# A change to a kernel

A Trainium2 kernel in raw Bass. Each change is traced through the code before it is run; then its result is given, and at the end why.

## The inputs

From the reference program:

~~~python
kernel_name = 'mk_sandwich_d1_jaxref_r2_9a5a61'
~~~

The reference program's inputs, by name, type and shape:

~~~text
L0_attn_x: float32 [2, 4096, 512]
L0_attn_w_qkv: float32 [1536, 512]
L0_attn_w_proj: float32 [512, 512]
L0_attn_b_proj: float32 [512]
L0_ffn_Wq: float32 [512, 512]
L0_ffn_Wk: float32 [512, 512]
L0_ffn_Wv: float32 [512, 512]
L0_ffn_Wqa: float32 [512, 64]
L0_ffn_Wqb: float32 [64, 512]
L0_ffn_Wka: float32 [512, 64]
L0_ffn_Wkb: float32 [64, 512]
L0_ffn_Wg1a: float32 [512, 16]
L0_ffn_Wg1b: float32 [16, 512]
L0_ffn_bg1: float32 [512]
L0_ffn_Wg2a: float32 [512, 16]
L0_ffn_Wg2b: float32 [16, 512]
L0_ffn_bg2: float32 [512]
L0_ffn_We: float32 [512, 4]
L0_ffn_Wga: float32 [512, 64]
L0_ffn_Wgb: float32 [64, 512]
L0_ffn_norm_w: float32 [64]
L0_ffn_Wo: float32 [512, 512]
~~~

## The kernel

This version passes the check below. Parts that the changes do not touch are left out, as marked.

~~~python
import concourse.bass as bass
from concourse import mybir
from contextlib import ExitStack
BATCH, SEQ, C = 2, 4096, 512
P = 128
KT = C // P
TILES = SEQ // P
GT = 4
GROUPS = TILES // GT
H1, D1 = 16, 32
H2, D2 = 8, 64
PAIRS = H2 // 2
NEXP = 4
REGION = 13060
PATHS = 1 + NEXP
# ... lines 16 to 31 left out
for _name, _n in (("ident", P), ("causal", P), ("centred", P), ("halves", 2), ("blocks", P),
                  ("score", NEXP), ("one_rows", 1),
# ... lines 34 to 37 left out
L_COLS = 2 * P + NEXP
def sandwich_kernel(nc, x_d, wqkv_d, wproj_d, bproj_d, wb_d, wl_d, ws_d, wo_d, nw_d, consts_d, out_d):
# ... lines 40 to 49 left out
    with ExitStack() as ctx:
        def sb(name, *shape, dt=f32):
            return ctx.enter_context(nc.sbuf_tensor(name, [P, *shape], dt))
# ... lines 53 to 108 left out
        v, vm = cut(2, C), cut(NEXP, C)
# ... lines 110 to 116 left out
        state0, statex = cut(PAIRS, P, own=1), cut(PAIRS, NEXP * D2, own=1)
        carry0, carryx = cut(PAIRS, P, own=1), cut(PAIRS, NEXP * D2, own=1)
        osum, osq = cut(C, own=1), cut(C, own=1)
# ... lines 120 to 147 left out
        lnv = sb("lnv", 3, 1)
        rstd = sb("rstd", 3, 1)
        lnv1, rstd1 = sb("lnv1", 1), sb("rstd1", 1)
        st1, mv1 = sb("st1", 6), sb("mv1", 2)
        ones = sb("ones", 1)
        lmax, ldiff, lexp, lsum, rr, rq = sb("lmax", 1), sb("ldiff", 4), sb("lexp", 4), sb("lsum", 1), sb("rr", 1), sb("rq", 1)
        lscore, lab, m4, hm = sb("lscore", 4), sb("lab", 1), sb("m4", 2, 4), sb("hm", NEXP, 2, dt=f16)
        kmax, ksum, krec, kfac = sb("kmax", H2), sb("ksum", H2), sb("krec", H2), sb("kfac", H2)
        oms, oln, ors = sb("oms", H2), sb("oln", H2), sb("ors", H2)
        psum = ctx.enter_context(nc.psum_tensor("psum", [P, 8, 512], f32))
        bank = [psum[:, i, :] for i in range(8)]
        bank16 = [x.bitcast(f16) for x in bank]
        sems = {}
        def S(name):
            if name not in sems:
                sems[name] = ctx.enter_context(nc.semaphore(name))
            return sems[name]
        CREDITS = {
# ... lines 166 to 179 stand in the diff
                S(name)
        def cur(n):
            return n + 2
        def prev(n):
            return n + 1
        def loads(n, p):
            return (n - p) * 8 + 16
        def wait_alone(eng, sem, value):
            eng.wait_ge(sem, value)
            eng.nop(nofuse=True)
        def whole(ap):
            return ap.rearrange("p a b -> p (a b)")
        def batches(eng):
            return eng.Fori(0, BATCH)
        block = ctx.enter_context(nc.Block())
        @block.sync
        def _(sp):
            def load_tile(u, slot):
# ... lines 198 to 210 left out
            with batches(sp) as b:
                g0 = b * GROUPS
                wait_alone(sp, S("x1_ok"), b * TILES + 1)
# ... lines 214 to 216 left out
                wait_alone(sp, S("xf_ok"), cur(g0 * GT))
                load_tile((g0 + 1) * GT, 0)
                with sp.Fori(b * GROUPS, b * GROUPS + GROUPS - 2) as g:
                    for t in range(1, GT + 1):
                        wait_alone(sp, S("xf_ok"), cur(g * GT + t))
                        load_tile(g * GT + t + GT, t % GT)
                for t in range(1, GT):
                    wait_alone(sp, S("xf_ok"), cur((g0 + GROUPS - 2) * GT + t))
# ... lines 225 to 229 left out
                for p in range(2):
                    wait_alone(sp, S("x1_ok"), j0 * 2 + 2 + p)
                    wait_alone(sp, S("qz_ok"), j0 * 2 + 2 + p)
                    load(j0 + 1, p)
                with sp.Fori(b * (TILES // 2) + 2, b * (TILES // 2) + TILES // 2) as j:
                    for p in range(2):
                        wait_alone(sp, S("x1_ok"), j * 2 + p)
                        wait_alone(sp, S("qz_ok"), j * 2 + p)
                        load(j, p)
                        store(j - 2, p)
                for p in range(2):
                    store(j0 + TILES // 2 - 2, p)
            for p in range(2):
                wait_alone(sp, S(f"out{p}"), BATCH * (TILES // 2 * 16) + 1)
        @block.tensor
        def _(pe):
            mm = nc.tensor.matmul
            for name in CREDITS["tensor"]:
                pe.sem_inc(S(name), 1)
            pe.wait_ge(S("setup"), 1)
            def mm3(out, lhs, rhs, start, stop):
                mm(out, lhs(0), rhs(0), start=start, stop=False)
                mm(out, lhs(0), rhs(1), start=False, stop=False)
                return mm(out, lhs(1), rhs(0), start=False, stop=stop)
# ... lines 254 to 262 stand in the diff
            def y_mm(n):
                pe.wait_ge(S("qz_ok"), cur(n))
                mm(bank[0], ones16[:, :], bias16[:, :], start=True, stop=False)
                for g in range(KT):
                    last = mm3(bank[0], lambda x: qz16[:, x, g, :], lambda x: mix[:, x, g, :], False, g == KT - 1)
                last.then_inc(S("y_pe"), 1)
            def xn_transpose(n, again):
                pe.wait_ge(S("xn_ok"), cur(n))
                if again:
                    pe.wait_ge(S("osum_ok"), n)
                    pe.wait_ge(S("out_ok"), n - 1)
                for g in range(KT):
                    for part in range(2):
                        at = (part * KT + g) * P
                        last = nc.tensor.transpose(bank16[7][:, at:at + P], xn[:, part, g * P:(g + 1) * P], ident16[:, :])
                last.then_inc(S("t_pe"), 1)
            def low_rank(n):
                pe.wait_ge(S("xnT_ok"), cur(n))
                for part in range(2):
                    for g in range(KT):
                        last = mm3(bank[7][:, part * P:(part + 1) * P], lambda x: wl[:, x, g, part * P:(part + 1) * P],
                            lambda x: xnT[:, x, g, :], g == 0, g == KT - 1)
                last.then_inc(S("low_pe"), 1)
            def route(n):
                pe.wait_ge(S("am1_ok"), prev(n))
                for g in range(KT):
                    last = mm3(bank[2][:, 0:NEXP], lambda x: xnT[:, x, g, :], lambda x: wl[:, x, g, 2 * P:],
                               g == 0, g == KT - 1)
                last.then_inc(S("route_pe"), 1)
            def label_bc(n):
                pe.wait_ge(S("labi_ok"), cur(n))
                pe.wait_ge(S("low_ok"), cur(n))
                mm(bank[7][:, 2 * P:3 * P], ones16[:, :], lab_i[:, :], start=True, stop=True).then_inc(S("rx_pe"), 1)
            def second(out, which, k):
                if which == 1:
                    return mm(out, low[:, 1, :], ws[:, 0, k, :], start=True, stop=True)
                mm(out, low[:, which, :], ws[:, 0, k, :], start=True, stop=False)
                return mm(out, low[:, which, :], ws[:, 1, k, :], start=False, stop=True)
            def gates(n):
                pe.wait_ge(S("low_ok"), cur(n))
                pe.wait_ge(S("am1_ok"), prev(n))
                pe.wait_ge(S("am2_ok"), prev(n))
                for k, which in ((0, 1), (1, 1), (2, 0)):
                    last = second(bank[4 + k], which, k)
                last.then_inc(S("g_pe"), 1)
            def wide(n, where, w0, done):
                for g in range(KT):
                    last = mm3(bank[where], lambda x: xnT[:, x, g, :], lambda x: wb[:, x, g, w0:w0 + C], g == 0, g == KT - 1)
                last.then_inc(S(done), 1)
            def project_v(n):
# ... lines 313 to 326 stand in the diff
                pe.wait_ge(S("ls_ok"), cur(n))
                second(bank[4], 2, 3).then_inc(S("q2_pe"), 1)
            def project_q1(n):
                pe.wait_ge(S("ls_ok"), cur(n))
                wide(n, 5, 0, "q1_pe")
# ... lines 332 to 343 stand in the diff
            def half_sums(n):
                pe.wait_ge(S("e1_ok"), cur(n))
                for pr in range(PAIRS):
                    f = slice(pr * P, (pr + 1) * P)
                    for x in range(2):
                        mm(bank[1][:, pr * 10:pr * 10 + 2], ls16[:, x, 0, f], halves16[:, :], start=(x == 0), stop=(x == 1))
                    for x in range(2):
                        last = mm(bank[1][:, pr * 10 + 2:pr * 10 + 10], ls16[:, x, 1, f],
                                  hm[:, :, :].rearrange("p e h -> p (e h)"), start=(x == 0), stop=(x == 1))
                last.then_inc(S("sum_pe"), 1)
            def transposes(n):
                pe.wait_ge(S("sil_ok"), cur(n))
                for src, where, ready in ((q1g, 5, "q1g_ok"), (k1g, 2, "k1g_ok"), (q2g, 4, "q2g_ok"), (k2g, 6, "k2g_ok")):
                    pe.wait_ge(S(ready), cur(n))
                    for g in range(PAIRS):
                        last = nc.tensor.transpose(bank[where][:, g * P:(g + 1) * P], src[:, g * P:(g + 1) * P], ident)
                    last.then_inc(S("tr_pe"), 1)
            def scores(n, path):
# ... lines 362 to 369 left out
            def state_products(n, p, ahead):
                pe.wait_ge(S("vm_ok"), cur(n))
                pe.wait_ge(S("exs_ok"), cur(n))
                for pr in range(PAIRS):
                    for odd in range(2):
                        h = 2 * pr + odd
                        mm(psum[odd * D2:odd * D2 + D2, 1, pr * D2:(pr + 1) * D2],
                           k1g[:, h * D2:(h + 1) * D2], v[:, p, h * D2:(h + 1) * D2], start=True, stop=True)
                pe.wait_ge(S("e2_ok"), cur(n))
                if ahead:
                    pe.wait_ge(S("x1_ok"), cur(n + 1))
                for pr in range(PAIRS):
                    for odd in range(2):
                        h = 2 * pr + odd
                        last = mm(psum[odd * D2:odd * D2 + D2, 3 * (pr // 2), (pr % 2) * 256:(pr % 2) * 256 + 256],
                                  k2g[:, h * D2:(h + 1) * D2], vm[:, :, h * D2:(h + 1) * D2], start=True, stop=True)
                last.then_inc(S("u_pe"), 1)
            by_row = bank[7].rearrange("p (f o r d) -> p f o r d", f=2, o=2, r=2)
            def inter(n, front):
# ... lines 389 to 398 stand in the diff
                        for odd in range(2):
# ... lines 400 to 406 stand in the diff
                    pe.wait_ge(S("same_ok"), cur(n + 1))
                for pr in range(PAIRS):
                    last = mm(by_row[:, pr // 2, :, pr % 2, :], q1T[:, pr, :], state0[:, pr, :].rearrange("p (o d) -> p o d", o=2),
                              start=(pr == 0), stop=False, skip_group_check=True)
                last.then_inc(S("inter_pe"), 1)
            def intra(n, p):
                pe.wait_ge(S("am_ok"), cur(n))
                for pr in range(PAIRS):
                    for odd in range(2):
                        h = 2 * pr + odd
                        last = mm(by_row[:, pr // 2, odd, pr % 2, :], am1[:, odd, pr, :], v[:, p, h * D2:(h + 1) * D2],
                                  start=False, stop=True, skip_group_check=True)
                last.then_inc(S("o_pe"), 1)
            def og_transpose(n, back):
                pe.wait_ge(S("og_ok"), cur(n))
                if back:
                    pe.wait_ge(S("osum_ok"), cur(n + 1))
                for g in range(KT):
                    for part in range(2):
                        at = (part * KT + g) * P
                        last = nc.tensor.transpose(bank16[7][:, at:at + P], og16[:, part, g * P:(g + 1) * P], ident16[:, :])
                last.then_inc(S("og_pe"), 1)
            def out_mm(n):
                pe.wait_ge(S("ogT_ok"), cur(n))
# ... lines 431 to 433 left out
            def step(n, p, front=True, back=True, tail=True, ahead=True):
                m, mp, t = n - 1, 1 - p, n - 2
                if front:
# ... lines 437 to 441 left out
                if back:
                    inter(m, front)
                    intra(m, mp)
                if front:
                    project_k2(n, back)
                    project_k(n, back)
                if ahead:
                    den(n + 1, mp, back=back)
                if front:
                    project_q1(n)
                if tail:
                    og_transpose(t, back)
                if front:
                    project_q2(n)
                    cumulate(n, back)
                if tail:
                    out_mm(t)
                if front:
# ... lines 460 to 462 left out
                if front:
# ... lines 464 to 466 left out
                if ahead:
                    xn_transpose(n + 1, back)
                if front:
                    scores(n, 1)
            with batches(pe) as b:
                def transpose4(g, p, t):
                    u = g * GT + t
                    pe.wait_ge(S("xn8_ok"), cur(u))
                    pe.wait_ge(S("xT4_full"), g * GT + max(t, 1))
                    for k in range(KT):
                        for part in range(2):
                            at = (part * KT + k) * P
                            last = nc.tensor.transpose(bank16[t % 2][:, at:at + P],
                                                       xn8[:, p * GT + t, part * C + k * P:part * C + (k + 1) * P], ident16[:, :])
                    last.then_inc(S("xT4_pe"), 1)
                def keys(g, p, t):
                    u = g * GT + t
                    pe.wait_ge(S("xT4_full"), cur(u))
                    pe.wait_ge(S("kl_ok"), prev(u))
# ... lines 486 to 497 left out
                def moments(g, p, t, first, final):
                    pe.wait_ge(S("kl_ok"), cur(g * GT + t))
# ... lines 500 to 519 left out
                pe.wait_ge(S("kacc_ok"), cur(b * TILES + TILES - 1))
# ... lines 521 to 537 left out
                den(n0, 0, ahead=False, back=False)
                pe.wait_ge(S("mix_ok"), b * 2 + 2)
                y_mm(n0)
                xn_transpose(n0, again=False)
                step(n0, 0, back=False, tail=False)
                step(n0 + 1, 1, tail=False)
# ... lines 544 to 548 left out
                step(n0 + TILES, 0, front=False, ahead=False)
                step(n0 + TILES + 1, 1, front=False, back=False, ahead=False)
        @block.scalar
        def _(act):
# ... lines 553 to 557 left out
            for k in range(KT):
                act.wait_ge(S(f"wqk{k}_in"), 16)
                ac(wqk[:, 0, k, :], w_in[:, k, :], ACT.Copy, scale=W_SCALE).then_inc(S("wqk_high"), 1)
# ... lines 561 to 566 left out
                ac(rstd[:, k, :], lnv[:, k, :], ACT.Exp, scale=-0.5).then_inc(S(f"rstd{k}"), 1)
            def to_cols(n, dst, where, k, done):
                act.wait_ge(S("tr_pe"), n * 4 + 2 + k)
                ac(dst.rearrange("p a b -> p (a b)"), bank[where], ACT.Copy).then_inc(S(done), 1)
            def ahead_centre(n, p):
                act.wait_ge(S(f"xb{p}_in"), loads(n, p))
                ac(junk[:, :], xb[:, p, :], ACT.Copy, scale=1.0 / C, accum_out=xmean[:, p, :]).then_inc(S("xmean_ok"), 1)
                act.wait_ge(S("xmean_ok"), n + 1)
                ac(xb[:, p, :], xb[:, p, :], ACT.Identity, bias=xmean[:, p, :], scale=-1.0).then_inc(S("xc_ok"), 1)
            def ahead_norm1(n):
                act.wait_ge(S("y_pe"), cur(n))
                rstd_of(n, 0, bank[0], eps_y)
            def ahead_norm2(n, p):
                act.wait_ge(S("x1_ok"), cur(n))
                rstd_of(n, 1, x1[:, p, :], zero_eps)
                act.wait_ge(S("rstd1"), n + 1)
                act.wait_ge(S("t_pe"), prev(n))
                ac(xn[:, 0], x1[:, p, :], ACT.Copy, scale=rstd[:, 1, :]).then_inc(S("xnh_ok"), 1)
            def ahead_full(n, p):
# ... lines 586 to 592 stand in the diff
            def ahead_z(n):
                act.wait_ge(S("den_pe"), cur(n))
                ac(bank[0], bank[0], ACT.Ln, bias=eps_z[:, :]).then_inc(S("zln_ok"), 1)
                act.wait_ge(S("zln_ok"), n + 1)
                ac(bank[0], bank[0], ACT.Exp, scale=-1.0).then_inc(S("z_ok"), 1)
            def front_low(n):
                act.wait_ge(S("low_pe"), cur(n))
                act.wait_ge(S("q2_pe"), prev(n))
                up, down = slice(0, LORA), slice(LORA, P)
                parts = bank[7][:, 0:2 * P].rearrange("p (x c) -> p x c", x=2)
                ac(low[up, 0:4:2, :], parts[up], ACT.Copy, scale=LOW_SCALE)
                ac(low[down, 1, :], parts[down, 0, :], ACT.Identity, bias=one_rows[down, :], scale=LOW_SCALE)
                ac(low[down, 3, :], parts[down, 1, :], ACT.Copy, scale=LOW_SCALE).then_inc(S("low1_ok"), 1)
            def front_label(n):
                act.wait_ge(S("lab_ok"), n + 1)
                act.wait_ge(S("rx_pe"), prev(n))
                ac(lab_i[:, :], ident16[:, :], ACT.Copy, scale=lab[:, :]).then_inc(S("labi_ok"), 1)
            def front_router(n):
                act.wait_ge(S("ldiff_ok"), cur(n))
                ac(lexp[:, :], ldiff[:, :], ACT.Exp, scale=1.0 / W_SCALE, accum_out=lsum[:, :]).then_inc(S("lexp_ok"), 1)
            def front_gates(n, part):
                if part == 1:
# ... lines 615 to 619 left out
                act.wait_ge(S("g_pe"), cur(n))
                act.wait_ge(S("ls_ok"), prev(n))
                ac(gch, psum[:, 4:7, :].rearrange("p a b -> p (a b)"), ACT.Abs).then_inc(S("abs_ok"), 1)
            def front_sig_high(n):
                act.wait_ge(S("ls_ok"), cur(n))
                ac(ls16[:, 0].rearrange("p a b -> p (a b)"), logsig[:, 0:2, :].rearrange("p a b -> p (a b)"), ACT.Copy,
# ... lines 626 to 628 left out
            def front_v(n, p):
                act.wait_ge(S("v_pe"), cur(n))
                ac(v[:, p, :], bank[1], ACT.Copy, scale=1.0 / W_SCALE).then_inc(S("v_ok"), 1)
# ... lines 632 to 634 left out
            def front_exps(n):
                act.wait_ge(S("cum1_pe"), cur(n))
                act.wait_ge(S("tr_pe"), n * 4 + 1)
                act.wait_ge(S("u_pe"), prev(n))
                ac(ep1, bank[1], ACT.Exp, scale=1.0 / LS_SCALE)
                ac(em1, bank[1], ACT.Exp, scale=-1.0 / LS_SCALE).then_inc(S("e1_ok"), 1)
                act.wait_ge(S("cum_pe"), cur(n))
                ac(ep2, bank[3], ACT.Exp, scale=1.0 / LS_SCALE)
                ac(em2, bank[3], ACT.Exp, scale=-1.0 / LS_SCALE).then_inc(S("e2_ok"), 1)
            def front_exs(n, p):
                act.wait_ge(S("sum_pe"), cur(n))
                act.wait_ge(S("state_ok"), prev(n))
                ac(exs[:, p, :, :, :].rearrange("p a b c -> p (a b c)"), bank[1][:, 0:PAIRS * 10], ACT.Exp,
                   scale=1.0 / LS_SCALE).then_inc(S("exs_ok"), 1)
            def front_transposed(n):
                act.wait_ge(S("inter_pe"), prev(n))
                act.wait_ge(S("a_pe"), n * 2 + 1)
                to_cols(n, q1T, 5, 0, "q1T_ok")
                to_cols(n, k1T, 2, 1, "k1T_ok")
            def front_transposed2(n):
                to_cols(n, q2T, 4, 2, "q2T_ok")
                to_cols(n, k2T, 6, 3, "k2T_ok")
            def back_square(n):
                act.wait_ge(S("osum_ok"), cur(n))
                act.wait_ge(S("oms_ok"), prev(n))
                ac(osq, osum, ACT.Square).then_inc(S("osq_ok"), 1)
            def back_rms(n):
                act.wait_ge(S("oms_ok"), n + 2)
                ac(oln[:, :], oms[:, :], ACT.Ln, bias=zero_eps[:, :], scale=1.0 / D2).then_inc(S("oln_ok"), 1)
                act.wait_ge(S("oln_ok"), n + 1)
                ac(ors[:, :], oln[:, :], ACT.Exp, scale=-0.5).then_inc(S("ors_ok"), 1)
            def back_og(n):
                act.wait_ge(S("og_pe"), cur(n))
                act.wait_ge(S("wo_pe"), prev(n))
                ac(ogT[:, :, :, :].rearrange("p x a b -> p (x a b)"), bank16[7], ACT.Copy).then_inc(S("ogT_ok"), 1)
            def back_norm3(n):
# ... lines 671 to 677 stand in the diff
                    front_v(n, p)
# ... lines 679 to 684 stand in the diff
                if front:
                    front_ke(n)
                    front_sig(n)
                if ahead:
                    ahead_z(n + 1)
                if tail:
                    back_og(t)
                if front:
                    front_exps(n)
                if back:
                    back_rms(m)
                if tail:
                    back_norm3(t)
                if front:
                    front_exs(n, p)
                if ahead:
                    ahead_centre(n + 1, 1 - p)
                    ahead_norm1(n + 1)
                if front:
                    front_transposed(n)
                if ahead:
# ... lines 706 to 715 stand in the diff
                    ac(lnv1[:, :], mv1[:, 1:2], ACT.Ln, bias=zero_eps[:, :]).then_inc(S("xlnv_ok"), 1)
                    act.wait_ge(S("xlnv_ok"), u + 1)
                    ac(rstd1[:, :], lnv1[:, :], ACT.Exp, scale=-0.5).then_inc(S("xrstd_ok"), 1)
                def full4(g, p, t):
                    act.wait_ge(S("xT4_pe"), cur(g * GT + t))
                    ac(xT4[:, p, :, :, t * P:(t + 1) * P].rearrange("p x k c -> p (x k) c"),
                       bank16[t % 2].rearrange("p (k c) -> p k c", k=2 * KT), ACT.Copy).then_inc(S("xT4_full"), 1)
                def key_high(u):
                    act.wait_ge(S("k_pe"), cur(u))
                    act.wait_ge(S("moment_pe"), prev(u))
                    act.wait_ge(S("kacc_ok"), prev(u))
                    ac(k16[:, 0, :], bank[2], ACT.Relu).then_inc(S("kh_ok"), 1)
                def query(g, m):
                    if m == 0:
                        act.wait_ge(S("q4_out"), g * (16 * GT) + 1)
                    act.wait_ge(S("q_pe"), g * KT + m + 2)
                    ac(q4[:, :, m, :], bank[3].rearrange("p (t c) -> p t c", t=GT), ACT.Relu,
                       scale=1.0 / W_SCALE).then_inc(S("q_read"), 1)
                def high(u, slot, moments_before=None):
                    act.wait_ge(S("xf_ok"), cur(u))
                    if moments_before is not None:
                        act.wait_ge(S("moment_pe"), prev(moments_before))
                    ac(xn8[:, slot, 0:C], xf, ACT.Copy).then_inc(S("xh_ok"), 1)
# ... lines 739 to 769 left out
                for j in range(2):
                    last = ac(moment[:, j, :], bank[4 + j], ACT.Copy)
                last.then_inc(S("moment_ok"), 1)
                for g in range(KT):
# ... lines 774 to 776 left out
                    last = ac(mix_f[:, g, :], bank[1 + g], ACT.Copy, scale=rk[:, g:g + 1])
# ... lines 778 to 784 left out
                step(n0, 0, back=False, tail=False)
                step(n0 + 1, 1, tail=False)
# ... lines 787 to 791 left out
                step(n0 + TILES, 0, front=False, ahead=False)
                step(n0 + TILES + 1, 1, front=False, back=False, ahead=False)
# ... lines 794 to 798 left out
        def _(pool):
# ... lines 800 to 816 left out
            def row_sums(w, rows):
                half = C // 2
                tree = fold[:, 0:rows, :]
                then_step(nc.gpsimd.tensor_tensor(tree, w[:, :, 0:half], w[:, :, half:C], ALU.add))
                while half > 1:
                    half //= 2
                    then_step(nc.gpsimd.tensor_tensor(tree[:, :, 0:half], tree[:, :, 0:half], tree[:, :, half:2 * half], ALU.add))
# ... lines 824 to 850 left out
            def late_gates():
# ... lines 852 to 855 left out
                nc.gpsimd.tensor_tensor(whole(ws[:, 0, 0:2, :]), whole(ws[:, 0, 0:2, :]), gate_rows, ALU.add).then_inc(S("late_split"), 1)
# ... lines 857 to 861 left out
                else:
                    centre_rows(wproj, KT)
                    pool.sem_inc(S("wproj_ok"), 1)
            def load_context_weights():
                pool.dma_start(wv, wqkv_d[:, :, 2 * C:3 * C]).then_inc(S("wv_in"), 16)
                pool.dma_start(wproj, wproj_d).then_inc(S("wproj_in"), 16)
            def add_keys(u):
                pool.wait_ge(S("kl_ok"), cur(u))
                pool.wait_ge(S("kacc_ok"), prev(u))
                nc.gpsimd.tensor_tensor(kacc, kacc, k16, ALU.add).then_inc(S("kacc_ok"), 1)
            def back_am(n):
                pool.wait_ge(S("am2_ok"), cur(n))
                pool.wait_ge(S("am1_ok"), cur(n))
                nc.gpsimd.tensor_tensor(am1[:, :, :, :], am1[:, :, :, :], am2[:, :, :, :], ALU.add).then_inc(S("am_ok"), 1)
            def front_vm(n, p):
                pool.wait_ge(S("v_ok"), cur(n))
                pool.wait_ge(S("hm_ok"), cur(n))
                wait_alone(pool, S("u_pe"), prev(n))
# ... lines 880 to 885 stand in the diff
                                        kfac[:, :].unsqueeze(2).to_broadcast([P, H2, D2]), ALU.mult).then_inc(S("kr_ok"), 1)
                pool.wait_ge(S("e2_ok"), cur(n))
                pool.wait_ge(S("kr_ok"), cur(n))
                nc.gpsimd.tensor_tensor(k2g, kd, em2, ALU.mult).then_inc(S("k2g_ok"), 1)
# ... lines 890 to 895 stand in the diff
                nc.gpsimd.tensor_tensor(statex.rearrange("p a (e d) -> p a e d", e=NEXP), carryx.rearrange("p a (e d) -> p a e d", e=NEXP),
                                        decay[:, :, 1:PATHS].unsqueeze(3).to_broadcast([P, PAIRS, NEXP, D2]),
                                        ALU.mult).then_inc(S("state_ok"), 1)
            def step(n, p, front=True, back=True):
                if back:
# ... lines 901 to 906 stand in the diff
                if b > 0:
                    wait_alone(pool, S("out_ok"), b * TILES + 1)
                    for p in range(2):
                        wait_alone(pool, S(f"out{p}"), b * (TILES // 2 * 16) + 1)
                    load_context_weights()
                nc.gpsimd.memset(kacc, 0.0).then_inc(S("kacc_zero"), 1)
                pool.wait_ge(S("kacc_zero"), b + 1)
                for t in range(TILES):
                    add_keys(b * TILES + t)
                    if b == 0 and 4 <= t < 19:
                        late_piece(t - 4)
                    if b == 0 and t == 19:
                        late_gates()
                        load_context_weights()
                    if t in (23, 25):
                        centre_projection(b, (t - 23) // 2)
                n0 = b * TILES
                step(n0, 0, back=False)
# ... lines 925 to 928 left out
                step(n0 + TILES, 0, front=False)
        @block.vector
        def _(dve):
# ... lines 932 to 952 left out
            def heads(ap):
                return ap.rearrange("p (h d) -> p h d", h=H2)
            def wide(ap, n):
                return ap.unsqueeze(2).to_broadcast([ap.shape[0], ap.shape[1], n])
            def split(n, dst, src, high, done):
                ve.tensor_copy(dst[:, 0], src).then_inc(S(high), 1)
                dve.wait_ge(S(high), n + 1)
                ve.tensor_tensor(dst[:, 1], src, dst[:, 0], ALU.subtract).then_inc(S(done), 1)
            def ahead_residual(n, p, again=True):
                if again:
                    dve.wait_ge(S("x1m_ok"), n)
                dve.wait_ge(S("rstd0"), n + 1)
                dve.wait_ge(S("xc_ok"), cur(n))
                ve.scalar_tensor_tensor(x1[:, p, :], bank[0], rstd[:, 0, :], xb[:, p, :], ALU.mult, ALU.subtract).then_inc(S("x1_ok"), 1)
            def ahead_low(n, p):
                dve.wait_ge(S("xnh_ok"), cur(n))
                ve.scalar_tensor_tensor(xn[:, 1], x1[:, p, :], rstd[:, 1, :], xn[:, 0], ALU.mult, ALU.subtract).then_inc(S("xn_ok"), 1)
            def back_masks(n):
                dve.wait_ge(S("a_pe"), n * 2 + 2)
                dve.wait_ge(S("o_pe"), prev(n))
                for odd in range(2):
                    last = ve.tensor_tensor(am1[:, odd, :, :], bank[(2, 5)[odd]].rearrange("p (a b) -> p a b", a=PAIRS),
                                            causal.unsqueeze(1).to_broadcast([P, PAIRS, P]), ALU.mult)
                last.then_inc(S("am1_ok"), 1)
            def back_masks2(n):
                dve.wait_ge(S("a_pe"), n * 2 + 3)
                dve.wait_ge(S("am_ok"), prev(n))
                for odd in range(2):
                    last = ve.tensor_tensor(am2[:, odd, :, :], bank[(4, 6)[odd]].rearrange("p (a b) -> p a b", a=PAIRS),
                                            same_c[:, :].unsqueeze(1).to_broadcast([P, PAIRS, P]), ALU.mult)
                last.then_inc(S("am2_ok"), 1)
            def back_carry1(n):
                dve.wait_ge(S("u_pe"), cur(n))
                dve.wait_ge(S("state_ok"), cur(n))
                for odd in range(2):
                    h = slice(odd * D2, odd * D2 + D2)
# ... lines 989 to 1012 stand in the diff
                up, down = slice(0, LORA), slice(LORA, P)
                g, g_low, g_copy = slice(ROW_G, ROW_ONE), slice(0, 2 * GLR), slice(2 * GLR, 4 * GLR)
                parts = bank[7][:, 0:2 * P].rearrange("p (x c) -> p x c", x=2)
                minus = (ALU.mult, ALU.subtract)
                ve.scalar_tensor_tensor(low[down, 0:4:2, :], parts[up], LOW_SCALE, low[up, 0:4:2, :], *minus)
                ve.scalar_tensor_tensor(low[g_low, 1, :], parts[g, 0, :], LOW_SCALE, low[g, 1, :], *minus)
                ve.tensor_scalar(low[g_copy, 1, :], parts[g, 0, :], LOW_SCALE, None, ALU.mult)
                ve.scalar_tensor_tensor(low[up, 3, :], parts[down, 1, :], LOW_SCALE, low[down, 3, :], *minus).then_inc(S("low_ok"), 1)
            def front_router(n):
                dve.wait_ge(S("route_pe"), cur(n))
                logits = bank[2][:, 0:NEXP]
                ve.reduce_max(lmax[:, :], logits, X).then_inc(S("lmax_ok"), 1)
                dve.wait_ge(S("lmax_ok"), n + 1)
                ve.scalar_tensor_tensor(lscore[:, :], logits, lmax[:, :], score, ALU.is_equal, ALU.mult).then_inc(S("lscore_ok"), 1)
                ve.tensor_scalar(ldiff[:, :], logits, lmax[:, :], None, ALU.subtract).then_inc(S("ldiff_ok"), 1)
            def front_label(n):
                dve.wait_ge(S("lscore_ok"), n + 1)
                ve.reduce_max(lab[:, :], lscore[:, :], X).then_inc(S("lab_ok"), 1)
            def front_onehot(n, p):
                dve.wait_ge(S("lab_ok"), n + 1)
                dve.wait_ge(S("vm_ok"), prev(n))
                ve.tensor_scalar(m4[:, p, :], score, lab[:, :], None, ALU.is_equal).then_inc(S("m4_ok"), 1)
                dve.wait_ge(S("m4_ok"), n + 1)
                dve.wait_ge(S("sum_pe"), prev(n))
                ve.tensor_tensor(hm[:, :, :], wide(m4[:, p, :], 2), halves.unsqueeze(1).to_broadcast([P, NEXP, 2]), ALU.mult).then_inc(S("hm_ok"), 1)
# ... lines 1038 to 1042 left out
            def front_masks(n):
                dve.wait_ge(S("rx_pe"), cur(n))
                dve.wait_ge(S("cum_pe"), prev(n))
# ... lines 1046 to 1048 left out
            def front_logsig(n):
                dve.wait_ge(S("ln_ok"), cur(n))
                dve.wait_ge(S("sum_pe"), prev(n))
                dve.wait_ge(S("sil_ok"), prev(n))
                ve.scalar_tensor_tensor(flat(logsig), psum[:, 4:7, :].rearrange("p a b -> p (a b)"), 0.0, gch,
# ... lines 1054 to 1061 left out
            def front_kmax(n):
                dve.wait_ge(S("k2_pe"), cur(n))
                ve.reduce_max(kmax[:, :], heads(bank[3]), X).then_inc(S("kmax_ok"), 1)
            def front_kdiff(n):
                dve.wait_ge(S("kmax_ok"), n + 1)
                dve.wait_ge(S("kr_ok"), prev(n))
                dve.wait_ge(S("k2g_ok"), prev(n))
# ... lines 1069 to 1076 left out
            def front_gated_1(n):
                dve.wait_ge(S("e1_ok"), cur(n))
                dve.wait_ge(S("q1_pe"), cur(n))
                ve.scalar_tensor_tensor(q1g, bank[5], D2 ** -0.5 / W_SCALE, ep1, ALU.mult, ALU.mult).then_inc(S("q1g_ok"), 1)
                ve.scalar_tensor_tensor(k1g, bank[2], 1.0 / W_SCALE, em1, ALU.mult, ALU.mult).then_inc(S("k1g_ok"), 1)
            def front_gated_q2(n):
                dve.wait_ge(S("e2_ok"), cur(n))
                dve.wait_ge(S("q2_pe"), cur(n))
                dve.wait_ge(S("rq_ok"), n + 1)
                ve.scalar_tensor_tensor(q2g, bank[4], rq[:, :], ep2, ALU.mult, ALU.mult).then_inc(S("q2g_ok"), 1)
            def front_decay(n, p):
                dve.wait_ge(S("exs_ok"), cur(n))
                dve.wait_ge(S("state_ok"), prev(n))
                ve.tensor_tensor(decay[:, :, :], exs[:, 1 - p, :, :, 1], exs[:, p, :, :, 0], ALU.mult).then_inc(S("decay_ok"), 1)
            def ahead_qz(n, p):
                dve.wait_ge(S("z_ok"), cur(n))
# ... lines 1093 to 1096 left out
            def ahead_qz_split(n):
                dve.wait_ge(S("qzf_ok"), n + 1)
                dve.wait_ge(S("y_pe"), prev(n))
                split(n, qz16.rearrange("p x a b -> p x (a b)"), qz[:, :], "qzh_ok", "qz_ok")
            def back_norm(n):
                dve.wait_ge(S("osq_ok"), cur(n))
                ve.reduce_sum(oms[:, :], heads(osq), X).then_inc(S("oms_ok"), 1)
            def back_normed(n):
                dve.wait_ge(S("ors_ok"), n + 1)
                dve.wait_ge(S("og_ok"), prev(n))
                ve.tensor_tensor(heads(og[:, :]), heads(osum), wide(ors[:, :], D2), ALU.mult).then_inc(S("on_ok"), 1)
            def back_gated(n, p):
                dve.wait_ge(S("on_ok"), cur(n))
                ve.tensor_tensor(og[:, :], og[:, :], sil[:, p, :], ALU.mult).then_inc(S("ogf_ok"), 1)
            def back_split(n):
                dve.wait_ge(S("ogf_ok"), n + 1)
                dve.wait_ge(S("og_pe"), prev(n))
                split(n, og16[:, :, :], og[:, :], "ogh_ok", "og_ok")
            def back_out(n, p):
                dve.wait_ge(S(f"out{p}"), (n - p) * 8 + 1)
                dve.wait_ge(S("rstd2"), n + 1)
                dve.wait_ge(S("x1m_ok"), cur(n))
                ve.scalar_tensor_tensor(ob[:, p, :], bank[7], rstd[:, 2, :], xr[:, p, :], ALU.mult, ALU.add).then_inc(S("out_ok"), 1)
            def step(n, p, front=True, back=True, tail=True, ahead=True):
                m, mp, t = n - 1, 1 - p, n - 2
                if back:
                    back_masks(m)
                    back_carry1(m)
                    back_masks2(m)
                if front:
# ... lines 1127 to 1135 stand in the diff
                    back_select(m, mp)
                if front:
                    front_prob(n)
                    front_logsig(n)
                if back:
                    back_join(m)
                if front:
                    front_kmax(n)
                    front_kdiff(n)
                    front_lslow(n)
                    front_kfac(n)
                    front_sil(n, p)
                if back:
                    back_norm(m)
                if ahead:
                    ahead_qz(n + 1, mp)
                    ahead_qz_split(n + 1)
                if front:
                    front_gated_1(n)
                    front_gated_q2(n)
                if back:
                    back_normed(m)
                    back_gated(m, mp)
                if tail:
                    back_out(t, p)
                if front:
                    front_decay(n, p)
                if back:
                    back_split(m)
                if ahead:
                    ahead_residual(n + 1, mp)
                    ahead_low(n + 1, mp)
            with batches(dve) as b:
# ... lines 1169 to 1175 left out
                def tile_normed(g, p, t):
                    u = g * GT + t
                    dve.wait_ge(S("xrstd_ok"), u + 1)
                    ve.tensor_scalar(xf, x4[:, t, :], mv1[:, 0:1], rstd1[:, :], ALU.subtract, ALU.mult).then_inc(S("xf_ok"), 1)
                    dve.wait_ge(S("xf_ok"), cur(u))
                    dve.wait_ge(S("xh_ok"), cur(u))
                    ve.tensor_tensor(xn8[:, p * GT + t, C:2 * C], xf, xn8[:, p * GT + t, 0:C], ALU.subtract).then_inc(S("xn8_ok"), 1)
                def key_low(u):
                    dve.wait_ge(S("kh_ok"), cur(u))
                    ve.scalar_tensor_tensor(k16[:, 1, :], bank[2], 0.0, k16[:, 0, :], ALU.max, ALU.subtract).then_inc(S("kl_ok"), 1)
# ... lines 1186 to 1224 left out
                ve.memset(carryx, 0.0).then_inc(S("carry_zero"), 1)
# ... lines 1226 to 1234 left out
                ahead_residual(n0, 0, again=False)
                ahead_low(n0, 0)
                step(n0, 0, back=False, tail=False)
                step(n0 + 1, 1, tail=False)
# ... lines 1239 to 1243 left out
                step(n0 + TILES, 0, front=False, ahead=False)
                step(n0 + TILES + 1, 1, front=False, back=False, ahead=False)
def layouts(i):
# ... lines 1247 to 1275 left out
    put("score", np.broadcast_to(np.arange(NEXP, 0, -1)[None], (P, NEXP)))
# ... lines 1277 to 1303 left out
~~~

## The check

Each version is built for the chip and then run in the instruction-level simulator with its race detector on. The run must end, and the outputs must be finite and agree with the reference within bounds. A version can fail by a data race, a semaphore race, a deadlock, NaN or inf, wrong values, a read of memory that it has not written, or a refusal by the build. The simulator fills memory that was never written with NaN and refuses most reads of bytes that still belong to an earlier tile. The race detector takes semaphore waits and drains, with what follows from them, as order. Queue order serves between TensorE's matmuls and transposes, except in the row-tile case below; on another engine it does not order a compute instruction's write after an earlier compute instruction's read, whatever the distance. It also counts as data races, when nothing orders them, two engines on one PSUM bank and 32-partition quadrant, reads included; two matmuls from different row tiles of one tiling mode into one bank and quadrant; and two Pool instructions in which different Q7 cores both read or both write the same 16 partitions, the cores being counted from each operand's start partition. A wait on an engine's compute instruction covers its earlier compute instructions. Most reads of SBUF or PSUM bytes last written under another tensor's name are refused, padding included.

## Change 1, to the kernel above

~~~diff
--- before.py
+++ after.py
@@ -166,14 +166,14 @@
             "scalar": ["xT4_full", "kh_ok", "q_read", "xh_ok",
                        "xnT_ok", "low1_ok", "labi_ok", "lexp_ok", "abs_ok", "ex_ok", "ln_ok", "sig_ok",
                        "v_ok", "ke_ok", "e1_ok", "e2_ok", "exs_ok", "q1T_ok", "k1T_ok", "q2T_ok", "k2T_ok",
-                       "osq_ok", "ogT_ok", "z_ok", "xc_ok", "xnh_ok", "x1m_ok"],
-            "vector": ["xn8_ok", "xf_ok", "kl_ok", "low_ok", "x1_ok", "xn_ok", "am1_ok", "am2_ok", "carry1_ok", "carry_ok", "ldiff_ok",
+                       "osq_ok", "ogT_ok", "z_ok", "xc_ok", "xnh_ok", "x1m_ok", "ux_ok"],
+            "vector": ["xn8_ok", "xf_ok", "kl_ok", "low_ok", "x1_ok", "xn_ok", "am1_ok", "am2_ok", "carry1_ok", "ldiff_ok",
                        "same_ok", "osum_ok", "ls_ok", "lsl_ok", "sil_ok", "kd_ok", "k1g_ok", "q1g_ok", "q2g_ok",
                        "qz_ok", "on_ok", "og_ok", "out_ok", "hm_ok"],
             "tensor": ["xT4_pe", "q_pe", "k_pe", "moment_pe", "y_pe", "tr_pe", "a_pe", "t_pe", "u_pe", "low_pe",
-                       "ix_pe", "inter_pe", "rx_pe", "route_pe", "g_pe", "o_pe", "k2_pe", "q1_pe", "q2_pe", "cum1_pe", "cum_pe", "sum_pe",
+                       "ia_pe", "ib_pe", "inter_pe", "rx_pe", "route_pe", "g_pe", "o_pe", "k2_pe", "q1_pe", "q2_pe", "cum1_pe", "cum_pe", "sum_pe",
                        "den_pe", "og_pe", "wo_pe", "v_pe"],
-            "gpsimd": ["kacc_ok", "am_ok", "vm_ok", "kr_ok", "k2g_ok", "state_ok"],
+            "gpsimd": ["kacc_ok", "am_ok", "vm_ok", "kr_ok", "k2g_ok", "state_ok", "carry_ok"],
         }
         for names in CREDITS.values():
             for name in names:
@@ -254,9 +254,9 @@
             def den(n, p, ahead=True, back=True):
                 pe.wait_ge(S(f"qb{p}_in"), loads(n, p))
                 if back:
-                    pe.wait_ge(S("sel_ok"), (n - 2) * 4 + 4)
+                    pe.wait_ge(S("sel_ok"), (n - 2) * 8 + 8)
                 if ahead:
-                    pe.wait_ge(S("carry_ok"), n)
+                    pe.wait_ge(S("ux_ok"), n)
                 for g in range(KT):
                     last = mm(bank[0][:, g * P:(g + 1) * P], kden[:, g, :], qb[:, p, g, :], start=True, stop=True)
                 last.then_inc(S("den_pe"), 1)
@@ -313,14 +313,14 @@
                 pe.wait_ge(S("carry1_ok"), prev(n))
                 wide(n, 1, 2 * C, "v_pe")
             def project_k2(n, back):
-                pe.wait_ge(S("carry_ok"), prev(n))
-                if back:
-                    pe.wait_ge(S("sel_ok"), (n - 1) * 4 + 4)
+                pe.wait_ge(S("ux_ok"), prev(n))
+                if back:
+                    pe.wait_ge(S("sel_ok"), (n - 1) * 8 + 4)
                 second(bank[3], 3, 4).then_inc(S("k2_pe"), 1)
             def project_k(n, back):
                 pe.wait_ge(S("ldiff_ok"), cur(n))
                 if back:
-                    pe.wait_ge(S("sel_ok"), (n - 1) * 4 + 4)
+                    pe.wait_ge(S("sel_ok"), (n - 1) * 8 + 4)
                 for g in range(KT):
                     mm3(bank[2], lambda x: xnT[:, x, g, :], lambda x: wb[:, x, g, C:2 * C], g == 0, g == KT - 1)
             def project_q2(n):
@@ -332,12 +332,12 @@
             def cumulate(n, back):
                 pe.wait_ge(S("v_ok"), cur(n))
                 if back:
-                    pe.wait_ge(S("sel_ok"), (n - 1) * 4 + 4)
+                    pe.wait_ge(S("sel_ok"), (n - 1) * 8 + 8)
                 pe.wait_ge(S("lsl_ok"), cur(n))
                 pe.wait_ge(S("same_ok"), cur(n))
                 pe.wait_ge(S("hm_ok"), cur(n))
                 pe.wait_ge(S("kd_ok"), cur(n))
-                pe.wait_ge(S("carry_ok"), prev(n))
+                pe.wait_ge(S("ux_ok"), prev(n))
                 for gate, weights, done in ((0, centred16[:, :], "cum1_pe"), (1, same_d[:, :], "cum_pe")):
                     mm(bank[1 + 2 * gate], weights, ls16[:, 0, gate, :], start=True, stop=False)
                     mm(bank[1 + 2 * gate], weights, ls16[:, 1, gate, :], start=False, stop=True).then_inc(S(done), 1)
@@ -389,10 +389,11 @@
                 pe.wait_ge(S("state_ok"), cur(n))
                 pe.wait_ge(S("q2T_ok"), cur(n))
                 pe.wait_ge(S("am1_ok"), cur(n))
-                pe.wait_ge(S("carry_ok"), cur(n))
+                pe.wait_ge(S("carry1_ok"), cur(n))
+                pe.wait_ge(S("ux_ok"), cur(n))
                 if front:
                     pe.wait_ge(S("ldiff_ok"), cur(n + 1))
-                for half in (1, 0):
+                for half, done in ((1, "ib_pe"), (0, "ia_pe")):
                     if half == 0 and front:
                         pe.wait_ge(S("v_ok"), cur(n + 1))
                     for r in range(2):
@@ -400,7 +401,7 @@
                             h = slice(odd * D2, odd * D2 + D2)
                             last = mm(psum[:, 2 * half + odd, r * 256:r * 256 + 256], q2T[h, 2 * half + r, :],
                                       statex[h, 2 * half + r, :], start=True, stop=True)
-                last.then_inc(S("ix_pe"), 1)
+                    last.then_inc(S(done), 1)
                 if not front:
                     pe.wait_ge(S("out_ok"), n)
                 if front:
@@ -586,7 +587,13 @@
                 act.wait_ge(S("t_pe"), cur(n))
                 act.wait_ge(S("q1_pe"), prev(n))
                 ac(xnT.rearrange("p x a b -> p (x a b)"), bank16[7], ACT.Copy).then_inc(S("xnT_ok"), 1)
-            def front_residual(n, p, again):
+            def front_products(n, half):
+                act.wait_ge(S("u_pe"), cur(n))
+                act.wait_ge(S("state_ok"), cur(n))
+                part = ac(carryx[:, 2 * half:2 * half + 2, :].rearrange("p a c -> p (a c)"), bank[3 * half], ACT.Copy)
+                if half:
+                    part.then_inc(S("ux_ok"), 1)
+            def back_residual(n, p, again):
                 if again:
                     act.wait_ge(S("out_ok"), n)
                 ac(xr[:, p, :], x1[:, p, :], ACT.Identity, bias=xmean[:, p, :]).then_inc(S("x1m_ok"), 1)
@@ -671,7 +678,7 @@
                 act.wait_ge(S("wo_pe"), cur(n))
                 rstd_of(n, 2, bank[7], eps_scaled)
             def step(n, p, front=True, back=True, tail=True, ahead=True):
-                m, t = n - 1, n - 2
+                m, mp, t = n - 1, 1 - p, n - 2
                 if front:
                     front_low(n)
                     front_label(n)
@@ -679,6 +686,9 @@
                     front_gates(n, 0)
                     front_router(n)
                     front_gates(n, 1)
+                if back:
+                    back_residual(m, mp, tail)
+                if front:
                     front_sig_high(n)
                 if back:
                     back_square(m)
@@ -706,10 +716,11 @@
                     ahead_norm2(n + 1, 1 - p)
                 if front:
                     front_transposed2(n)
+                    front_products(n, 0)
                 if ahead:
                     ahead_full(n + 1, 1 - p)
                 if front:
-                    front_residual(n, p, tail)
+                    front_products(n, 1)
             with batches(act) as b:
                 def norm_tile(u):
                     act.wait_ge(S("xmv_ok"), u + 1)
@@ -880,6 +891,10 @@
                 for e in range(NEXP):
                     last = nc.gpsimd.tensor_scalar(vm[:, e, :], v[:, p, :], m4[:, p, e:e + 1], 1.0, ALU.mult, ALU.mult)
                 last.then_inc(S("vm_ok"), 1)
+            def back_carry(n):
+                pool.wait_ge(S("ux_ok"), cur(n))
+                pool.wait_ge(S("state_ok"), cur(n))
+                nc.gpsimd.tensor_tensor(carryx, carryx, statex, ALU.add).then_inc(S("carry_ok"), 1)
             def front_k2(n):
                 pool.wait_ge(S("kfac_ok"), n + 1)
                 nc.gpsimd.tensor_tensor(kd.rearrange("p (h d) -> p h d", h=H2), kd.rearrange("p (h d) -> p h d", h=H2),
@@ -890,6 +905,7 @@
             def front_state(n):
                 pool.wait_ge(S("decay_ok"), n + 1)
                 pool.wait_ge(S("inter_pe"), prev(n))
+                pool.wait_ge(S("carry1_ok"), prev(n))
                 pool.wait_ge(S("carry_ok"), prev(n))
                 pool.wait_ge(S("vm_ok"), cur(n))
                 nc.gpsimd.tensor_tensor(state0, carry0, decay[:, :, 0].unsqueeze(2).to_broadcast([P, PAIRS, P]), ALU.mult)
@@ -901,6 +917,9 @@
                     back_am(n - 1)
                 if front:
                     front_vm(n, p)
+                if back:
+                    back_carry(n - 1)
+                if front:
                     front_k2(n)
                     front_state(n)
             for b in range(BATCH):
@@ -989,24 +1008,23 @@
                     last = ve.tensor_tensor(carry0[h, :, h], bank[1][h, 0:PAIRS * D2].rearrange("p (a b) -> p a b", a=PAIRS),
                                             state0[h, :, h], ALU.add)
                 last.then_inc(S("carry1_ok"), 1)
-            def back_carry(n):
-                for half in range(2):
-                    last = ve.tensor_tensor(carryx[:, 2 * half:2 * half + 2, :], bank[3 * half].rearrange("p (r c) -> p r c", r=2),
-                                            statex[:, 2 * half:2 * half + 2, :], ALU.add)
-                last.then_inc(S("carry_ok"), 1)
             def back_select(n, p):
                 dve.wait_ge(S("osq_ok"), prev(n))
                 dve.wait_ge(S("on_ok"), prev(n))
-                dve.wait_ge(S("ix_pe"), cur(n))
-                to = osum.rearrange("p (h d) -> p h d", h=H2)
-                of = psum[:, 0:4, :].rearrange("p b (r e d) -> p (b r) e d", r=2, e=NEXP)
-                ve.tensor_scalar(to, of[:, :, 0, :], m4[:, p, 0:1], None, ALU.mult).then_inc(S("sel_ok"), 1)
-                for e in range(1, NEXP):
-                    dve.wait_ge(S("sel_ok"), n * 4 + e)
-                    ve.scalar_tensor_tensor(to, of[:, :, e, :], m4[:, p, e:e + 1], to, ALU.mult, ALU.add).then_inc(S("sel_ok"), 1)
+                for half, ready in ((1, "ib_pe"), (0, "ia_pe")):
+                    dve.wait_ge(S(ready), cur(n))
+                    to = osum[:, half * 256:half * 256 + 256].rearrange("p (h d) -> p h d", h=H2 // 2)
+                    of = psum[:, 2 * half:2 * half + 2, :].rearrange("p b (r e d) -> p (b r) e d", r=2, e=NEXP)
+                    for e in range(NEXP):
+                        if e == 0:
+                            chosen = ve.tensor_scalar(to, of[:, :, e, :], m4[:, p, e:e + 1], None, ALU.mult)
+                        else:
+                            dve.wait_ge(S("sel_ok"), n * 8 + (1 - half) * 4 + e)
+                            chosen = ve.scalar_tensor_tensor(to, of[:, :, e, :], m4[:, p, e:e + 1], to, ALU.mult, ALU.add)
+                        chosen.then_inc(S("sel_ok"), 1)
             def back_join(n):
                 dve.wait_ge(S("o_pe"), cur(n))
-                dve.wait_ge(S("sel_ok"), n * 4 + 4)
+                dve.wait_ge(S("sel_ok"), n * 8 + 8)
                 ve.tensor_tensor(osum, bank[7], osum, ALU.add).then_inc(S("osum_ok"), 1)
             def front_low(n):
                 dve.wait_ge(S("low1_ok"), cur(n))
@@ -1127,9 +1145,6 @@
                     front_router(n)
                     front_low(n)
                     front_label(n)
-                if back:
-                    back_carry(m)
-                if front:
                     front_onehot(n, p)
                     front_masks(n)
                 if back:
~~~

### Trace

1. Hunks in order.
- CREDITS: adds `ux_ok` (scalar); splits `ix_pe` into `ia_pe`, `ib_pe`; moves `carry_ok` from vector to gpsimd.
- `den`: waits `sel_ok` at 8 per tile and `ux_ok`; bank 0.
- `project_k2`, `project_k`: banks 3 and 2, half-way `sel_ok`.
- `cumulate`: banks 1 and 3, full `sel_ok`, `ux_ok`.
- `inter`: waits `carry1_ok` and `ux_ok`; one increment per half.
- ACT: new `front_products` (banks 0, 3 into `carryx`); the residual moves from the end of step n to step n+1 as `back_residual`.
- ACT `step`: call sites.
- Pool: new `back_carry`; `front_state` gains `carry1_ok`.
- DVE: `back_carry` removed; `back_select` split by halves; `back_join` constant; call site removed.

2. Credits and counts. Each credit semaphore starts at 1 and gains 1 per tile, so tile k done is k+2 = `cur(k)`. `ux_ok` is incremented only in half 1, once per front step; `carry_ok` once per back step; both run 32 times a batch. `ia_pe` and `ib_pe` gain one each per `inter`. `den(n + 1)` waits `ux_ok >= n+1`, tile n-1; the first tile needs only the credit. Counts agree.

3. `sel_ok` has no credit. Tile 0: half 1 takes values 1 to 4, with waits `n * 8 + (1 - half) * 4 + e` = 1, 2, 3; half 0 takes 5 to 8 with waits 5, 6, 7. Its first instruction writes other columns of `osum`, so it needs no wait on 4. Tile 31 goes from 248 to 256. `project_k2(n)` waits `(n - 1) * 8 + 4`, which is half 1 of tile n-1; `den(n + 1)` waits `(n - 1) * 8 + 8`; `back_join` waits n*8+8. All match, and DVE is the only incrementer.

4. Does the split select read the right banks? For half 1, `psum[:, 2:4, :]` with index (b r) = odd*2+r goes to `osum[:, 256:512]` as 4 heads of 64. The old view had b = 2*half+odd over eight rows, so rows 4 to 7 lie at column 256. Same layout, shapes [128,4,64] on both sides. `ib_pe` follows the matmuls into banks 2 and 3, `ia_pe` those into 0 and 1.

5. Could PE write a bank that DVE still selects from? After value 4, banks 2 and 3 are finished with, and `project_k2` and `project_k` write exactly 3 and 2. DVE is then in banks 0 and 1. `cumulate` (1, 3) and `den` (0) wait for 8. Bank conflicts are by bank and quadrant in the Trainium skill's PSUM page, so separate banks may run together.

6. Banks 0 and 3 as read by ACT. `front_products` waits `u_pe` at `cur(n)`, covering all state matmuls. The next writers are `inter(n)` (waits `ux_ok` at `cur(n)`), and then `project_k2(n+1)`, `cumulate` and `den`, which also wait for tile n. The increment sits on bank 3's copy, issued after bank 0's, and a wait covers earlier ACT instructions. Bank 1 lost its cover through the old DVE `carry_ok`; `inter` now waits `carry1_ok` itself, and `project_v` does already.

7. The `carryx` chain for tile n. Pool `front_state(n)` reads it and gives `state_ok`; ACT waits `state_ok` at `cur(n)` and overwrites both halves; Pool `back_carry(n)` waits `ux_ok` and `state_ok` and adds `statex`; `front_state(n+1)` waits `carry_ok` at `prev(n+1)`. That last wait also closes Pool's overwrite of `statex` after its own read. PE's reads of `statex` and `state0` close by `inter_pe`; DVE's read of `state0` and write of `carry0` close by the new `carry1_ok` wait. The sum is the same products plus decayed state, in float32.

8. Operands. ACT reads [128,512] of PSUM and writes [128,512] of SBUF, two contiguous 256-wide rows; the bank layout `(pr % 2) * 256` matches. Pool's add touches only SBUF, all operands on the same start partition, so each core keeps its own partitions.

9. At batch 1, is DVE's `ve.memset(carryx, 0.0)` ordered after Pool's `back_carry(31)`? Pool then runs `add_keys(32)`, giving `kacc_ok`; ACT `key_high(33)` waits `kacc_ok` at `prev(33)`, and DVE `key_low(33)` waits `kh_ok`. The memset is printed after those definitions; the call of the key loop is left out. With the loop ahead of the memset the chain closes. In the other direction, `decay_ok` from DVE after the memset guards `front_state(32)`.

10. The moved residual: does `xmean[:, mp]` get rewritten too soon? `back_residual(m)` reads it early in ACT step n; `ahead_centre(n + 1, 1 - p)` writes the same slot later in that step. ACT queue order does not close a write after a read. Between them `back_rms(m)` waits `oln_ok` at m+1, incremented by an ACT instruction issued after the residual, which covers it.

11. `x1[:, mp]`: `ahead_residual(n + 1, mp)` waits `x1m_ok >= n+1`, tile n-1 = m, now incremented earlier in the same step n. For `xr`, `back_residual(m)` waits `out_ok >= m`, tile m-2, finished in DVE step n-1. Step n0+1 has tail False, so tile n0 skips that wait; in batch 1 its slot's reader was tile n0-2, long before DVE work that ACT has waited for. `back_out(t)` needs `x1m_ok` of n-2, made in step n-1; tile 31's is made in step n0+TILES, where back is True. No count is lost.

12. Is there a cycle? ACT `front_products(n, 0)` waits `u_pe(n)`. `state_products(n)` needs `x1_ok(n+1)`, hence `x1m_ok(m)` and `rstd0`, both earlier on ACT. `state_ok(n)` needs `decay_ok`, `inter_pe(m)`, `carry_ok(m)` and `carry1_ok(m)`; Pool's `back_carry(m)` needs ACT's end of step n-1. `inter(m)` needs `ldiff_ok(n)` and `v_ok(n)`, each before the select on DVE and before the products on ACT. `ahead_full(n+1)` stands between the halves and needs `t_pe(n+1)`, which needs no `ux_ok(n)`. No loop appears.

13. The removed end-of-step `out_ok` wait could have covered ACT's next front work. `front_low`, `front_label`, `front_v` and `front_router` carry `q2_pe`, `rx_pe`, `v_pe` and `ldiff_ok` of their own. The gate writing `gch` waits `ls_ok`; some lines of `front_gates` are left out.

14. The riskiest new access is ACT's overwrite of `carryx` amid Pool's reads and adds; `state_ok` at `cur(n)` and `ux_ok` at `cur(n)` close it both ways. Batch-boundary ordering rests partly on unseen lines. No fault was found, so a pass is forecast.

Verdict before the run: it passes the check (chance of passing: 84 in 100).

### Result

The version passed the check.

## Why change 1 passed

A near version failed with a data race:

~~~text
PsumBankConflict: PSUM bank conflict (core 0): PE WRITE(psum) and the earlier DVE READ(psum) both use PSUM bank 1, partitions 0-31, and nothing orders them: the earlier instruction is DVE instruction #1927 and engine PE is only synchronized with DVE instructions through #1926.
Prior Instruction I-6179 : DVE TensorTensor wait:S[state_ok]>=R[DVE_tmp_5298] out=[dt.float32@region2_set+5632:[[13056, 64], [128, 4], [1, 64]]] in=[dt.float32@psum_set+512:[[4096, 64], [1, 256]], dt.float32@region2_set+4096:[[13056, 64], [128, 4], [1, 64]]] op=AluOpType.add 
[cut]
~~~

From that version to this one:

~~~diff
--- before.py
+++ after.py
@@ -390,4 +390,5 @@
                 pe.wait_ge(S("q2T_ok"), cur(n))
                 pe.wait_ge(S("am1_ok"), cur(n))
+                pe.wait_ge(S("carry1_ok"), cur(n))
                 pe.wait_ge(S("ux_ok"), cur(n))
                 if front:
~~~

The easiest place to break was PSUM bank 1 in `inter`. The old `pe.wait_ge(S("carry_ok"), cur(n))` waited on a DVE instruction queued after `back_carry1`, so it also covered DVE's read of `bank[1]`. With `carry_ok` moved to Pool, its replacement `ux_ok` follows ACT's copies of banks 0 and 3 and says nothing of bank 1. The added `pe.wait_ge(S("carry1_ok"), cur(n))` restores the cover. The increment sits on the second add, and the wait covers the first.

The near version lacks only that line. Its message names a DVE add waiting on `state_ok`, reading `psum_set+512` (bank 1, start partition 0): `back_carry1` with `odd` 0, DVE #1927. PE was synchronized only through #1926, likely the last `back_masks` product, known through `am1_ok`. The PE write is likely `psum[:, 2 * half + odd, ...]` with half 0 and odd 1.

The likely step is the one with `front=False`. With `front`, half 0 waits for `v_ok` of the next tile, so `project_v` must already have run on PE, and its wait `carry1_ok` at `prev` names the same tile. The drain step has neither.

The rule is in the stated check and the message. The Trainium skill's PSUM page likewise calls a TensorE write against a VectorE read in one bank and quadrant a collision. On a chip: not run.

The trace in hindsight. The forecast was right. Step 6 decided it: it saw that bank 1 lost its cover with DVE's `carry_ok` and named the new `carry1_ok` wait in `inter`. It did not separate the drain step, where `project_v` gives no second cover; that is likely the only step that needs the line. Step 14 ranked the `carryx` overwrite as riskiest, whereas the near run failed on bank 1.

Step 2 is too wide in saying that each credit semaphore gains 1 per tile: `transposes` gives `tr_pe` 4 per tile, and the waits on `a_pe` step by 2. The credit semaphores that the change adds or moves do gain 1 per tile, so nothing rested on it. No other false step was found. Steps 9, 11 and 13 rested partly on left-out lines (the key loop, the batch boundary, the gate waits). The pass settles those doubts for the simulator only.

To carry over. When work moves from one engine to another, list what the old engine's semaphore covered through earlier instructions on its queue, and check each such PSUM bank again, above all in the drain step where the front's waits are skipped.
